# A change to a kernel

A Trainium2 kernel in raw Bass. Each change is traced through the code before it is run; then its result is given, and at the end why.

## The inputs

The reference program's inputs, by name, type and shape:

~~~text
L0_attn_a_x: float32 [16, 256, 128]
L0_attn_a_Wq: float32 [128, 128]
L0_attn_a_bq: float32 [128]
L0_attn_a_Wk: float32 [128, 128]
L0_attn_a_bk: float32 [128]
L0_attn_a_Wv: float32 [128, 128]
L0_attn_a_bv: float32 [128]
L0_attn_a_Wo: float32 [128, 128]
L0_attn_a_bo: float32 [128]
L0_attn_a_rw: float32 [16, 8, 64]
L0_attn_b_Wq: float32 [128, 128]
L0_attn_b_bq: float32 [128]
L0_attn_b_Wk: float32 [128, 128]
L0_attn_b_bk: float32 [128]
L0_attn_b_Wv: float32 [128, 128]
L0_attn_b_bv: float32 [128]
L0_attn_b_Wo: float32 [128, 128]
L0_attn_b_bo: float32 [128]
L0_ffn_wqkv: float32 [2, 128, 1536]
L0_ffn_q_scale: float32 [2, 64]
L0_ffn_k_scale: float32 [2, 64]
L0_ffn_wo: float32 [2, 512, 128]
L0_ffn_ln_g: float32 [2, 128]
L0_ffn_ln_b: float32 [2, 128]
L0_ffn_w1: float32 [2, 128, 682]
L0_ffn_b1: float32 [2, 682]
L0_ffn_w2: float32 [2, 341, 128]
L0_ffn_b2: float32 [2, 128]
~~~

## The kernel

This version passes the check below. Parts that the changes do not touch are left out, as marked.

~~~python
from contextlib import ExitStack, contextmanager
import numpy as np
import concourse.bass as bass
from concourse import mybir
F32 = mybir.dt.float32
F32R = mybir.dt.float32r
BF16 = mybir.dt.bfloat16
ACT = mybir.ActivationFunctionType
ALU = mybir.AluOpType
AX = mybir.AxisListType
P = 128
SEQS, SEQ, DIM = 16, 256, 128
TOK = SEQS * SEQ
PAIR = 2 * SEQ
PAIRS = TOK // PAIR
DEPTH = 2
HEADS, DH, WINDOW = 8, 64, 64
INNER = HEADS * DH
CHUNKS = INNER // P
HID = int(DIM * 4 * 2 / 3)
HID_CHUNKS = [(0, P), (P, P), (2 * P, HID - 2 * P)]
EPS_LN = 1e-5
MASKED = -1e30
SS_SCALE = 2.0 ** 40
SS_BIAS = 2.0 ** -64
NORM_MIN = 1e-24
def rotary_tables():
    half = np.arange(0, DH, 2, dtype=np.float64)
    freq = 1.0 / 10000.0 ** (half / DH)
    t = np.arange(SEQ, dtype=np.float64)
    ang = t[:, None] * freq[None]
    base = (half + 0.4 * DH) / (1.4 * DH)
    scale = base[None] ** ((t - SEQ // 2) / (WINDOW // 2))[:, None]
    two = lambda a: np.concatenate([a, a], 1)
    cos, sin, scale = two(np.cos(ang)), two(np.sin(ang)), two(scale)
    sign = np.where(np.arange(DH) < DH // 2, -1.0, 1.0)[None]
    qk_scale = 8.0
    tabs = np.stack([cos * scale * qk_scale, sign * sin * scale * qk_scale, cos / scale, sign * sin / scale], 1)
    return np.ascontiguousarray(tabs.reshape(2, P, 4, DH).transpose(1, 0, 2, 3)).astype(np.float32)
def window_masks():
    i = np.arange(P)[:, None]
    j = np.arange(P)[None]
    m0 = i - j
    m1 = WINDOW + i % WINDOW - j
    return np.concatenate([np.where((d >= 0) & (d <= WINDOW), 0.0, MASKED) for d in (m0, m1)], 1)
def constants():
    return {
        "c_rot": rotary_tables(),
        "c_mask": window_masks().astype(np.float32),
        "c_ident": np.eye(P, dtype=np.float32),
        "c_cent": (np.eye(P) - 1.0 / DIM).astype(np.float32),
        "c_hm": (np.arange(P)[:, None] // A_F == np.arange(16)[None] // A_DK).astype(np.float32),
        "c_mean": np.full((P, P), 1.0 / DIM, np.float32),
        "c_sel": np.stack([np.arange(P)[:, None] // 16 + 8 * h == np.arange(P)[None] // 8 for h in range(2)], 1).astype(np.float32),
        "c_dm": (np.arange(P)[:, None] % 16 == np.arange(16)[None]).astype(np.float32),
    }
def load_block(nc, K):
    with nc.Block() as block:
        @block.sync
        def _(sp):
# ... lines 61 to 69 stand in the diff
            pool.memset(K.ssb[:], SS_BIAS)
            pool.memset(K.mhalf[:], -0.5)
# ... lines 72 to 78 stand in the diff
                    pe.wait_ge(K.s.xt_out, j - 1)
                for q in range(4):
                    mm = pe.transpose(K.proj[j % 2][:, q * P:(q + 1) * P], K.tok[:, 4 * j + q, :], K.ident[:])
# ... lines 82 to 89 stand in the diff
                dve.tensor_copy(K.X[:, j * PAIR:(j + 1) * PAIR], K.proj[j % 2][:]).then_inc(K.s.xt_out, 1)
def store_block(nc, K):
    with nc.Block() as block:
        @block.vector
        def _(dve):
            for j in range(PAIRS):
                sl = slice(j * PAIR, (j + 1) * PAIR)
                dve.tensor_tensor(K.X[:, sl], K.X[:, sl], K.Y[:, sl], ALU.add).then_inc(K.s.fin_sum, 1)
            for j in range(PAIRS):
                dve.wait_ge(K.s.fin_t, j + 1)
                dve.tensor_copy(K.tok[:, 4 * j:4 * j + 4, :], K.proj[j % 2][:].rearrange("p (q c) -> p q c", c=P)).then_inc(K.s.fin_out, 1)
        @block.tensor
        def _(pe):
            for j in range(PAIRS):
                pe.wait_ge(K.s.fin_sum, j + 1)
                if j >= 2:
                    pe.wait_ge(K.s.fin_out, j - 1)
                for q in range(4):
                    t0 = j * PAIR + q * P
                    mm = pe.transpose(K.proj[j % 2][:, q * P:(q + 1) * P], K.X[:, t0:t0 + P], K.ident[:])
                mm.then_inc(K.s.fin_t, 1)
        @block.sync
        def _(sp):
            out = K.out.rearrange("b (u p) c -> p (b u) c", p=P)
            for j in range(PAIRS):
                sp.wait_ge(K.s.fin_out, j + 1)
                sp.dma_start(out[:, 4 * j:4 * j + 4, :], K.tok[:, 4 * j:4 * j + 4, :]).then_inc(K.s.stored, 16)
            sp.wait_ge(K.s.stored, 16 * PAIRS)
def norm_block(nc, K, n, add_y=False, split=False, layer=None):
    S = K.s
    cent = (K.pt[0], K.pt[1], K.sc[0], K.sc[1])
    var = (K.ss, K.ob)
    pair = lambda p: slice(p * PAIR, (p + 1) * PAIR)
    with nc.Block() as block:
        if layer is not None:
            @block.sync
            def _(sp):
                load_attention_weights(sp, K, layer)
        @block.gpsimd
        def _(pool):
            if add_y:
                for p in range(PAIRS):
                    pool.tensor_tensor(K.X[:, pair(p)], K.X[:, pair(p)], K.Y[:, pair(p)], ALU.add).then_inc(S.ln_add, 1)
            if layer is not None:
                pool.memset(K.hs, 0.0)
                split_attention_weights(pool, K, layer)
        @block.tensor
        def _(pe):
            def centre(p):
                if add_y:
                    pe.wait_ge(S.ln_add, p + 1)
                if p >= 4:
                    pe.wait_ge(S.ln_nrm, PAIRS * n + p - 3)
                pe.matmul(cent[p % 4][:], K.cent_w[:], K.X[:, pair(p)], start=True, stop=True).then_inc(S.ln_cent, 1)
            def variance(p):
                pe.wait_ge(S.ln_sq, PAIRS * n + p + 1)
                if p >= 2:
                    pe.wait_ge(S.ln_log, PAIRS * n + p - 1)
                pe.matmul(var[p % 2][:], K.mean_w[:], K.lnq[:, p % 2], start=True, stop=True).then_inc(S.ln_var, 1)
            centre(0)
            centre(1)
            for p in range(PAIRS):
                if p + 2 < PAIRS:
                    centre(p + 2)
                variance(p)
        @block.scalar
        def _(act):
            act.preload_act_table_set("natural_log_exp_and_others")
            def square(p):
                act.wait_ge(S.ln_cent, PAIRS * n + p + 1)
                if p >= 2:
                    act.wait_ge(S.ln_var, PAIRS * n + p - 1)
                act.activation(K.lnq[:, p % 2], cent[p % 4][:], ACT.Square).then_inc(S.ln_sq, 1)
            def inverse_root(p):
                act.wait_ge(S.ln_var, PAIRS * n + p + 1)
                act.activation(K.lnl[:, p % 2], var[p % 2][:], ACT.Ln, bias=K.eps[:]).then_inc(S.ln_log, 1)
                act.wait_ge(S.ln_log, PAIRS * n + p + 1)
                if p >= 2:
                    act.wait_ge(S.ln_nrm, PAIRS * n + p - 1)
                act.activation(K.lnr[:, p % 2], K.lnl[:, p % 2], ACT.Exp, scale=-0.5).then_inc(S.ln_rstd, 1)
# ... lines 170 to 200 left out
def split_attention_weights(pool, K, n):
# ... lines 202 to 206 left out
    pool.tensor_tensor(K.tab[:], K.rot, K.cols[:].unsqueeze(1).broadcast_to([P, 2, 4, DH]), ALU.mult)
# ... lines 208 to 231 left out
tokens = lambda t: slice(t * P, (t + 1) * P)
# ... lines 233 to 265 left out
def times_cos(dve, K, n, j, w, banks):
# ... lines 267 to 270 left out
    return dve.tensor_tensor(heads(K.m1[:, r, w]), heads(banks[w][:]),
                             K.tab[:, t % 2, 2 * w].unsqueeze(1).broadcast_to([P, HEADS, DH]), ALU.mult)
def times_sin(dve, K, n, j, w, banks):
# ... lines 274 to 277 left out
    return dve.tensor_tensor(halves(K.m2[:, r, w]), halves(banks[w][:])[:, :, ::-1],
                             K.tab[:, t % 2, 2 * w + 1].rearrange("p (a d) -> p a d", a=2).unsqueeze(1).broadcast_to(
# ... lines 280 to 296 left out
    S = K.s
    dve.wait_ge((S.f_h0, S.f_h1)[q % 2], 16 * PAIRS * n + 32 * (q // 2 + 1))
    if q >= 2:
        dve.wait_ge(S.f_v, TILES * n + 4 * (q - 1))
    dve.tensor_copy(K.hhi[:, q % 2], K.hs[:, q % 2]).then_inc(S.f_hi, 1)
def squares(act, K, n, j, banks):
    S = K.s
    for w in range(2):
        act.wait_ge(S.f_q, 2 * TILES * n + 2 * j + w + 1)
        if w == 0 and j >= 1:
            act.wait_ge(S.f_ss, TILES * n + j)
        act.activation(K.sq[:, w], banks[w][:], ACT.Square).then_inc(S.f_sq, 1)
def keep_values(act, K, n, m, bank):
    S = K.s
    q, t = divmod(m, 4)
    act.wait_ge(S.f_v, TILES * n + m + 1)
    if q >= 2 and t == 0:
        act.wait_ge(S.f_pv, TILES * n + 4 * (q - 1))
    act.copy(K.v[:, q % 2, slot(t)], bank[:]).then_inc(S.f_ve, 1)
def keep_queries(act, K, n, j, bank):
    S = K.s
    q, t = divmod(j, 4)
    act.wait_ge(S.f_ttq, TILES * n + j + 1)
    if q >= 2 and t == 0:
        act.wait_ge(S.f_sc, 2 * TILES * n + 8 * (q - 1))
    act.copy(K.qT[:, q % 2, :, tokens(t)], blocks(bank[:])).then_inc(S.f_tq, 1)
def sums(pool, K, n, j):
    S, r = K.s, j % 2
    for w in range(2):
        pool.wait_ge(S.f_m, 2 * TILES * n + 2 * j + w + 1)
        if j >= 2:
            pool.wait_ge((S.f_ttq, S.f_ttk)[w], TILES * n + j - 1)
        pool.tensor_tensor(K.sm[:, r, w], K.m1[:, r, w], K.m2[:, r, w], ALU.add).then_inc(S.f_sum, 1)
def scale(pool, K, n, j):
    S, r = K.s, j % 2
    for w in (1, 0):
        pool.wait_ge(S.f_sum, 2 * TILES * n + 2 * j + w + 1)
        pool.wait_ge(S.f_rn, TILES * n + j + 1)
        pool.tensor_tensor(heads(K.sm[:, r, w]), heads(K.sm[:, r, w]),
                           K.rnt[:, r, w * HEADS:(w + 1) * HEADS].unsqueeze(2).broadcast_to([P, HEADS, DH]),
                           ALU.mult).then_inc(S.f_scl, 1)
def low_parts(pool, K, n, q):
    S = K.s
    pool.wait_ge(S.f_hi, PAIRS * n + q + 1)
    pool.tensor_tensor(K.hlo[:, q % 2], K.hs[:, q % 2], K.hhi[:, q % 2].bitcast(F32), ALU.subtract).then_inc(S.f_lo, 1)
def attention_block(nc, K, n):
    S = K.s
    pt = K.pt
    begin = 0 if n % DEPTH else FIRST
    with nc.Block() as block:
        @block.sync
        def _(sp):
            def middle_values(q):
                b = q % 2
                for s in range(2):
                    sp.wait_ge(S.f_ve, TILES * n + 4 * q + 2 * s + 2)
                    sp.dma_start(K.v[0:64, b, 3 * s + 1], K.v[64:128, b, 3 * s]).then_inc((S.f_vm0, S.f_vm1)[b], 16)
                    sp.dma_start(K.v[64:128, b, 3 * s + 1], K.v[0:64, b, 3 * s + 2]).then_inc((S.f_vm0, S.f_vm1)[b], 16)
            if begin < 0:
                load_shifted(sp, K, n, 0)
                load_shifted(sp, K, n, 1)
            load_mlp_weights(sp, K, n)
            for q in range(PAIRS):
                if q + 2 < PAIRS:
                    load_shifted(sp, K, n, q + 2)
                middle_values(q)
        @block.tensor
        def _(pe):
            def values(m, i):
                if i >= 2:
                    pe.wait_ge(S.f_ot, TILES * n + i - 1)
                elif m >= 1:
                    pe.wait_ge(S.f_ve, TILES * n + m)
                split_product(pe, K, K.ob[:], m // 4, m % 4, 2).then_inc(S.f_v, 1)
            def scores(i):
                p, c = divmod(i, 4)
                b = p % 2
                if c == 0:
                    pe.wait_ge(S.f_tq, TILES * n + 4 * (p + 1))
                    pe.wait_ge(S.f_tk, TILES * n + 4 * (p + 1))
# ... lines 377 to 384 stand in the diff
                        keys = slice(first, s * SEQ + (w + 1) * WINDOW)
                        rows = slice(s * SEQ + w * WINDOW, s * SEQ + (w + 1) * WINDOW)
                        at = s * SEQ + w // 2 * P
                        for e in range(2):
                            r = slice(e * DH, (e + 1) * DH)
                            mm = pe.matmul(K.sc[e][w % 2 * 64:w % 2 * 64 + 64, at:at + keys.stop - keys.start],
                                           K.qT[r, b, c, rows], K.kT[r, b, c, keys], start=False, stop=(s == 1 and w >= 2))
                            if s == 1 and w == 2:
                                mm.then_inc(S.f_sc, 1)
            def turn_probabilities(i):
                for e in range(2):
                    pe.wait_ge(S.f_pn, 2 * TILES * n + 2 * i + e + 1)
                    pe.wait_ge((S.f_tq, S.f_tk)[e], TILES * n + min(i + LEAD, TILES))
                    for k in range(4):
                        mm = pe.transpose(pt[e][:, tokens(k)], K.prob[:, i % 2, e, k], K.ident[:])
                    mm.then_inc(S.f_pt, 1)
            def attend(i):
                p, c = divmod(i, 4)
                b, r = p % 2, i % 2
                if c == 0:
                    pe.wait_ge((S.f_vm0, S.f_vm1)[b], 32 * PAIRS * n + 64 * (p // 2 + 1))
                pe.wait_ge(S.f_p0, TILES * n + i + 1)
                pe.wait_ge(S.f_p1, TILES * n + i + 1)
                pe.wait_ge(S.f_ve, TILES * n + min(i + 5, TILES))
                if i + 5 > TILES:
                    pe.wait_ge(S.f_ot, TILES * n + i)
                for s in range(2):
                    for k, (q0, q1) in enumerate(((0, P), (P, P + 64), (P + 64, SEQ))):
                        for e in range(2):
                            hc = slice((2 * c + e) * DH, (2 * c + e + 1) * DH)
                            blk = 2 * s + min(k, 1)
                            q = slice(0, P) if k == 0 else slice((k - 1) * 64, k * 64)
                            mm = pe.matmul(K.ob[e * DH:(e + 1) * DH, s * SEQ + q0:s * SEQ + q1],
                                           K.v[:, b, 3 * s + k, hc], K.ptb[:, r, e, blk, q], start=True, stop=True)
                mm.then_inc(S.f_pv, 1)
            def turn_tile(i, j, w):
                if i >= 1:
                    pe.wait_ge((S.f_p0, S.f_p1)[w], TILES * n + i)
                elif j >= 1:
                    pe.wait_ge((S.f_tq, S.f_tk)[w], TILES * n + j)
                transposes(pe, K, n, j, w, pt[w])
            def project(i):
                p, c = divmod(i, 4)
                pe.wait_ge(S.f_ot, TILES * n + i + 1)
                if c == 0 and p >= 1:
                    pe.wait_ge(S.f_y, PAIRS * n + p)
                pe.matmul(K.ss[:], K.wo[:, c], K.ot[:, c], start=(c == 0), stop=(c == CHUNKS - 1)).then_inc(S.f_wo, 1)
            for i in range(begin, LAST):
                if 0 <= i + LEAD < TILES:
                    query_key(pe, K, n, i + LEAD, K.proj)
                if 0 <= i < TILES:
                    scores(i)
                if 0 <= i + 3 < TILES:
                    values(i + 3, i)
                if 1 <= i <= TILES:
                    turn_probabilities(i - 1)
                if 2 <= i:
                    project(i - 2)
                if 0 <= i + LEAD - 1 < TILES:
                    turn_tile(i, i + LEAD - 1, 1)
                if 1 <= i <= TILES:
                    attend(i - 1)
                if 0 <= i + LEAD - 1 < TILES:
                    turn_tile(i, i + LEAD - 1, 0)
        @block.vector
        def _(dve):
            def maxima(i):
                for e in range(2):
                    dve.wait_ge(S.f_sc, 2 * TILES * n + 2 * i + e + 1)
                    dve.tensor_reduce(K.nmax[:, e], blocks(K.sc[e][:]), AX.X, ALU.max, negate=True).then_inc(S.f_mx, 1)
            def keep_probabilities(i):
                dve.wait_ge(S.f_pt, 2 * TILES * n + 2 * i + 1)
                if i >= 2:
                    dve.wait_ge(S.f_pv, TILES * n + i - 1)
                dve.tensor_copy(K.ptb[:, i % 2, 0], blocks(pt[0][:])).then_inc(S.f_p0, 1)
            def inverses(i):
                dve.wait_ge(S.f_ex, 2 * TILES * n + 2 * i + 2)
                dve.reciprocal(K.rden[:, i % 2], K.den[:, i % 2]).then_inc(S.f_rd, 1)
            def residual(p):
                sl = slice(p * PAIR, (p + 1) * PAIR)
# ... lines 465 to 490 left out
        def _(act):
            act.preload_act_table_set("natural_log_exp_and_others")
            def exponentials(i):
                r = i % 2
                for e in range(2):
# ... lines 496 to 498 left out
                    for k in range(4):
                        ins = act.activation(K.prob[:, r, e, k], K.sc[e][:, tokens(k)], ACT.Exp,
# ... lines 501 to 536 left out
        def _(pool):
            def normalise(i):
                r = i % 2
                for e in range(2):
                    pool.wait_ge(S.f_rd, TILES * n + i + 1)
                    pool.tensor_tensor(K.prob[:, r, e], K.prob[:, r, e], K.rden[:, r, e].unsqueeze(2).broadcast_to([P, 4, P]),
# ... lines 543 to 558 left out
def mlp_block(nc, K, n):
# ... lines 560 to 562 left out
    cent = (K.pt[0], K.pt[1], K.sc[0], K.sc[1])
    var = (K.ss, K.ob)
    pair = lambda p: slice(p * PAIR, (p + 1) * PAIR)
    with nc.Block() as block:
# ... lines 567 to 579 left out
        def _(pool):
            pool.memset(K.shifted[64:128].rearrange("p (s t) -> p s t", t=SEQ)[:, :, 0:1], 0.0).then_inc(S.g_z, 1)
            if (n + 1) % DEPTH:
# ... lines 583 to 585 left out
                for j in range(LEAD):
# ... lines 587 to 590 left out
                    pool.tensor_tensor(K.rnt[:, j % 2], K.ssc[:], K.mhalf[:].broadcast_to([P, 2 * HEADS]), ALU.pow).then_inc(S.f_rn, 1)
# ... lines 592 to 594 left out
        def _(pe):
# ... lines 596 to 609 left out
            def up(x):
# ... lines 611 to 615 left out
                for side in (1, 0):
                    bank = (K.proj if side else K.sc)[x % 2]
# ... lines 618 to 710 left out
        def _(dve):
# ... lines 712 to 724 left out
            def gate(x):
# ... lines 726 to 731 left out
                dve.scalar_tensor_tensor(K.u[0:hn, x % 2], K.sc[x % 2][0:hn, :], K.colb[0:hn, 2 * m:2 * m + 1],
# ... lines 733 to 770 left out
def linear_attention_block(nc, K, A):
    S = K.s
    d = K.d
    maps = (K.proj[0], K.proj[1], K.sc[0], K.sc[1])
# ... lines 775 to 799 left out
    with nc.Block() as block:
        @block.tensor
        def _(pe):
# ... lines 803 to 806 left out
            def query_key(g, w):
                sl = slice(g * PAIR, (g + 1) * PAIR)
# ... lines 809 to 813 left out
            def values(g):
                pe.wait_ge(S.a_qk, 2 * g + 2)
                for t in range(4):
                    ts = slice(g * PAIR + t * P, g * PAIR + (t + 1) * P)
                    mm = split_product(proj[:, t * P:(t + 1) * P], (K.HI[:, ts], K.LO[:, ts]), (A.w_hi[:, 2], A.w_lo[:, 2]))
                mm.then_inc(S.a_q, 1)
            def feature_maps(g, x):
# ... lines 821 to 824 left out
                def key(kk, u):
                    r = slice(32 * (2 * jp + kk), 32 * (2 * jp + kk + 1))
# ... lines 827 to 832 left out
                for kk in range(2):
                    r = slice(32 * (2 - 2 * jp + kk), 32 * (2 - 2 * jp + kk + 1))
# ... lines 835 to 948 left out
        def _(pool):
            for g in range(PAIRS):
                for x in range(4):
                    a, jp = divmod(x, 2)
                    for kk in range(2):
# ... lines 954 to 956 left out
                        pool.tensor_tensor(part, part, A.eps[:].unsqueeze(2).broadcast_to([P, 2, 256]), ALU.add).then_inc(S.a_ke, 1)
        @block.vector
        def _(dve):
            def keep_values(g):
# ... lines 961 to 963 left out
                dve.tensor_tensor(A.v[:, g % 2, :, :, 0:16], proj[:].rearrange("p (t m d) -> p t m d", t=4, d=16),
                                  A.bv[:].rearrange("p (m d) -> p m d", d=16).unsqueeze(1).broadcast_to([P, 4, A_M, 16]),
# ... lines 966 to 977 left out
            def select(g):
# ... lines 979 to 981 left out
                for r in range(2):
                    ins = dve.tensor_tensor(A.k2[:, :, r, :, 16 * r:16 * r + 16],
                                            kvt[:].rearrange("p (s r c d) -> p s r c d", s=2, r=2, d=16)[:, :, r],
                                            A.hm[:].unsqueeze(1).unsqueeze(1).broadcast_to([P, 2, A_M, 16]), ALU.mult)
# ... lines 986 to 991 left out
            def residual(g):
                sl = slice(g * PAIR, (g + 1) * PAIR)
# ... lines 994 to 1027 left out
def column_attention_block(nc, K, B):
    S = K.s
    d = K.d
    score_banks = (K.proj[0], K.proj[1], K.sc[0], K.sc[1])
# ... lines 1032 to 1061 left out
    bank = lambda g, j: score_banks[j] if g == 0 else K.ob
    with nc.Block() as block:
        @block.sync
        def _(sp):
# ... lines 1066 to 1073 left out
            def load(q):
# ... lines 1075 to 1078 left out
                for r in range(B_ROWS):
                    for tile, at, parts in ((B.ks, 0, (2, 4)), (B.qs, 0, (0, 2)), (B.ks, 2, (2, 4)), (B.qs, 2, (1, 2)), (B.qs, 3, (0, 1))):
                        rows = slice(r * B_STEP + at * B_DH, r * B_STEP + (at + parts[1] - parts[0]) * B_DH)
# ... lines 1082 to 1119 left out
        def _(pe):
            def product(g, j):
                sl = slice(g * PAIR, (g + 1) * PAIR)
# ... lines 1123 to 1127 left out
            def scores(q, G, h):
# ... lines 1129 to 1133 left out
                for n, c in enumerate(B_HALVES[h]):
                    r, at = c // B_PER, c % B_PER * 4 + G
                    rows = slice(r * B_STEP, r * B_STEP + 4 * B_DH)
# ... lines 1137 to 1193 left out
        def _(dve):
# ... lines 1195 to 1218 left out
            def widen(q):
# ... lines 1220 to 1222 left out
                for ah in range(2):
                    src = K.pt[0][:, ah * P:(ah + 1) * P].rearrange("p (c k) -> p c k", k=32)[:, :, 0:4]
                    ins = dve.tensor_tensor(B.z[:, ah].rearrange("p (c k t) -> p c k t", c=4, k=4),
                                            src.unsqueeze(3).broadcast_to([P, 4, 4, B_T]),
                                            B.dm[:].unsqueeze(1).unsqueeze(1).broadcast_to([P, 4, 4, B_T]), ALU.mult)
# ... lines 1228 to 1234 left out
            def residual(q):
                sl = slice(q * SEQ, (q + 1) * SEQ)
# ... lines 1237 to 1276 left out
class Semaphores:
    def __init__(self, new):
        self.const_in = new("const_in")
# ... lines 1280 to 1394 left out
def ffn(nc, K, rep):
    with ExitStack() as ctx:
        def sb(name, shape, dt=F32):
            return ctx.enter_context(nc.sbuf_tensor(f"ffn{rep}_" + name, shape, dt))
        K.wqkv_hi = sb("wqkv_hi", [P, 3, INNER], F32R)
        K.wqkv_lo = sb("wqkv_lo", [P, 3, INNER], F32R)
        K.w1_hi = sb("w1_hi", [P, 6 * P], F32R)[:, 0:2 * HID]
        K.w1_lo = sb("w1_lo", [P, 6 * P], F32R)[:, 0:2 * HID]
        K.wo = sb("wo", [P, CHUNKS, P])
        K.w2 = sb("w2", [P, 3, P])
        K.colb = sb("colb", [P, 6])
        K.cols = sb("cols", [P, 4, DH])
        K.tab = sb("tab", [P, 2, 4, DH])
        K.hhi = sb("hhi", [P, 2, PAIR], F32R)
        K.hlo = sb("hlo", [P, 2, PAIR], F32R)
        K.v = sb("v", [P, 2, 6, INNER])
        K.ss16 = sb("ss16", [P, 2 * HEADS])
        K.ssc = sb("ssc", [P, 2 * HEADS])
        K.lss = sb("lss", [P, 2 * HEADS])
        K.rnt = sb("rnt", [P, 2, 2 * HEADS])
        K.nmax = sb("nmax", [P, 2, 4])
        K.den = sb("den", [P, 2, 2, 4])
        K.rden = sb("rden", [P, 2, 2, 4])
        K.prob = sb("prob", [P, 2, 2, 4, P])
        K.ptb = sb("ptb", [P, 2, 2, 4, P])
        K.ot = sb("ot", [P, CHUNKS, PAIR])
        K.m1, K.m2, K.sm = K.pa, K.pb, K.rsum
        K.sq, K.hs = K.rn[:, 0], K.rn[:, 1]
        K.qT = sb("qT", [P, 2, CHUNKS, PAIR])
        K.kT = sb("kT", [P, 2, CHUNKS, PAIR])
        K.normed, K.shifted = (x[:].rearrange("p b c t -> p (b c t)") for x in (K.qT, K.kT))
        K.stage = K.v[:].rearrange("p a b c -> p (a b c)")
        K.rot = K.stage[:, 3 * INNER:4 * INNER].rearrange("p (a b d) -> p a b d", a=2, b=4)
        K.stage1 = sb("stage1", [P, 2 * HID])
        K.ghi = sb("ghi", [P, 2, PAIR], F32R)
        K.glo = sb("glo", [P, 2, PAIR], F32R)
        K.gl, K.u = (x[:, 0].rearrange("p e k j -> p e (k j)") for x in (K.prob, K.ptb))
        n = rep * DEPTH
        norm_block(nc, K, 2 * rep + 1, layer=n)
        for l in range(DEPTH):
            attention_block(nc, K, n + l)
            mlp_block(nc, K, n + l)
def linear_attention(nc, K):
    with ExitStack() as ctx:
        def sb(name, shape, dt=F32):
            return ctx.enter_context(nc.sbuf_tensor("linear_" + name, shape, dt))
        A = Bag()
        A.w = sb("w", [P, 4, P])
        A.b = sb("b", [P, 3])
        A.eps = sb("eps", [P, 1])
        A.bv = sb("bv", [P, P])
        A.hm = sb("hm", [P, 16])
        A.bd = sb("bd", [P, 4 * A_F])
        A.w_hi = sb("w_hi", [P, 3, P], F32R)
        A.w_lo = sb("w_lo", [P, 3, P], F32R)
        A.q = sb("q", [P, 2, PAIR])
        A.k = sb("k", [P, 2, PAIR])
        A.v = sb("v", [P, 2, 4, A_M, 32])
        A.kp = sb("kp", [P, 4, A_HEADS * A_F])
        A.qp = sb("qp", [P, 2, A_M, PAIR])
        A.kvs = sb("kvs", [P, PAIR])
        A.k2 = sb("k2", [P, 2, 2, A_M, 32])
        A.lnd = sb("lnd", [P, PAIR])
        A.rd = sb("rd", [P, PAIR])
        A.on = sb("on", [P, PAIR])
        linear_attention_block(nc, K, A)
def column_attention(nc, K):
    with ExitStack() as ctx:
        def sb(name, shape, dt=F32):
            return ctx.enter_context(nc.sbuf_tensor("column_" + name, shape, dt))
        B = Bag()
        B.w = sb("w", [P, 4, P])
        B.b = sb("b", [P, 4])
        B.bs = sb("bs", [P, 2])
        B.w_hi = sb("w_hi", [P, 3, P], F32R)
        B.w_lo = sb("w_lo", [P, 3, P], F32R)
        B.full = sb("full", [P, 2, PAIR])
        B.hi = sb("hi", [P, 2, PAIR], F32R)
        B.lo = sb("lo", [P, 2, PAIR], F32R)
        B.qs = sb("qs", [P, 2, B_G, B_RUN], F32R)
        B.ks = sb("ks", [P, 2, B_G, B_RUN], F32R)
        B.kh = sb("kh", [P, 2, B_RUN // B_T, SEQ], F32R)
        B.E = sb("E", [P, 8, 2, SEQ])
        B.nm = sb("nm", [P, 8, 2])
        B.dn = sb("dn", [P, 8, 2])
        B.rd = sb("rd", [P, 4, 4, 2, 4])
        B.r = sb("r", [P, SEQ])
        B.z = sb("z", [P, 2, SEQ])
        B.sel = sb("sel", [P, 2, P])
        B.dm = sb("dm", [P, B_T])
        B.o = sb("o", [P, SEQ])
        B.scr = nc.dram_tensor("qk_parts", [SEQS, B_ROWS, 4, B_DH, B_G, B_RUN], F32, kind="Internal").ap()
        column_attention_block(nc, K, B)
@contextmanager
def split_parts(nc, K, stage):
    with nc.sbuf_tensor(stage + "_HI", [P, TOK], F32R) as K.HI, nc.sbuf_tensor(stage + "_LO", [P, TOK], F32R) as K.LO:
        yield
def build(nc, d, out):
    with ExitStack() as ctx:
        K = Bag()
        K.d, K.out = d, out
        K.s = Semaphores(lambda name: ctx.enter_context(nc.semaphore(name)))
        def sb(name, shape, dt=F32):
            return ctx.enter_context(nc.sbuf_tensor(name, shape, dt))
        def ps(name):
            return ctx.enter_context(nc.psum_tensor(name, [P, 512], F32))
        K.X = sb("X", [P, TOK])
        K.Y = sb("Y", [P, TOK])
# ... lines 1503 to 1509 stand in the diff
        K.ssb = sb("ssb", [P, 1])
        K.mhalf = sb("mhalf", [P, 1])
        K.rsb = sb("rsb", [P, 1])
        K.colp = sb("colp", [P, 3])
        K.rn = sb("rn", [P, 2, 2, PAIR])
        K.pa = sb("pa", [P, 2, 2, PAIR])
        K.pb = sb("pb", [P, 2, 2, PAIR])
        K.rsum = sb("rsum", [P, 2, 2, PAIR])
        K.lnq, K.lnl, K.lnr, K.lnf = K.pb[:, 0], K.pb[:, 1], K.rsum[:, 0], K.rsum[:, 1]
        K.proj = [ps("proj0"), ps("proj1")]
        K.sc = [ps("sc0"), ps("sc1")]
        K.pt = [ps("pt0"), ps("pt1")]
        K.ss, K.ob = ps("ss"), ps("ob")
        load_block(nc, K)
        with split_parts(nc, K, "linear"):
            K.split_n = 0
            norm_block(nc, K, 0, split=True)
            linear_attention(nc, K)
        ffn(nc, K, 0)
        with split_parts(nc, K, "column"):
            K.split_n = 1
            norm_block(nc, K, 2, add_y=True, split=True)
            column_attention(nc, K)
        ffn(nc, K, 1)
        store_block(nc, K)
OUT_SHAPE = (SEQS, SEQ, DIM)
def kernel(**inputs):
    import concourse.bacc as bacc
    from concourse.bass_utils import run_bass_kernel_spmd
    nc = bacc.Bacc("TRN2", target_bir_lowering=False, num_devices=1)
    arrays = {k: np.ascontiguousarray(v) for k, v in inputs.items()} | constants()
    d = {k: nc.dram_tensor(k, a.shape, mybir.dt.from_np(a.dtype), kind="ExternalInput").ap() for k, a in arrays.items()}
    out = nc.dram_tensor("out", OUT_SHAPE, F32, kind="ExternalOutput").ap()
    build(nc, d, out)
    r = run_bass_kernel_spmd(nc, [arrays], core_ids=[0])
    return r.results[0]["out"]
~~~

## The check

Each version is built for the chip and then run in the instruction-level simulator with its race detector on. The run must end, and the outputs must be finite and agree with the reference within bounds. A version can fail by a data race, a semaphore race, a deadlock, NaN or inf, wrong values, a read of memory that it has not written, or a refusal by the build. The simulator fills memory that was never written with NaN and refuses most reads of bytes that still belong to an earlier tile. The race detector takes semaphore waits and drains, with what follows from them, as order. Queue order serves between TensorE's matmuls and transposes, except in the row-tile case below; on another engine it does not order a compute instruction's write after an earlier compute instruction's read, whatever the distance. It also counts as data races, when nothing orders them, two engines on one PSUM bank and 32-partition quadrant, reads included; two matmuls from different row tiles of one tiling mode into one bank and quadrant; and two Pool instructions in which different Q7 cores both read or both write the same 16 partitions, the cores being counted from each operand's start partition. A wait on an engine's compute instruction covers its earlier compute instructions. Most reads of SBUF or PSUM bytes last written under another tensor's name are refused, padding included.

## Change 1, to the kernel above

~~~diff
--- before.py
+++ after.py
@@ -61,9 +61,11 @@
             sp.dma_start(K.ident[:], K.d["c_ident"]).then_inc(K.s.const_in, 16)
             sp.dma_start(K.tok[:], K.d["L0_attn_a_x"].rearrange("b (u p) c -> p (b u) c", p=P)).then_inc(K.s.x_in, 16)
             sp.dma_start(K.rsum[:, 0, 0, 0:2 * P], K.d["c_mask"]).then_inc(K.s.const_in, 16)
+            for r in range(2):
+                sp.dma_start(K.rsum[64 * r:64 * r + 64, 0, 0, 2 * P:4 * P], K.d["c_mask"][64 - 64 * r:128 - 64 * r]).then_inc(K.s.const_in, 16)
             sp.dma_start(K.mean_w[:], K.d["c_mean"]).then_inc(K.s.const_in, 16)
             sp.dma_start(K.cent_w[:], K.d["c_cent"]).then_inc(K.s.const_in, 16)
-            sp.wait_ge(K.s.const_in, 16 * 4)
+            sp.wait_ge(K.s.const_in, 16 * 6)
         @block.gpsimd
         def _(pool):
             pool.memset(K.eps[:], EPS_LN)
@@ -72,7 +74,7 @@
             pool.memset(K.rsb[:], float(20.0 * np.log(2.0)))
         @block.tensor
         def _(pe):
-            pe.wait_ge(K.s.const_in, 16 * 4)
+            pe.wait_ge(K.s.const_in, 16 * 6)
             pe.wait_ge(K.s.x_in, 16)
             for j in range(PAIRS):
                 if j >= 2:
@@ -82,8 +84,8 @@
                 mm.then_inc(K.s.xt_done, 1)
         @block.vector
         def _(dve):
-            dve.wait_ge(K.s.const_in, 16 * 4)
-            dve.tensor_copy(K.mask[:], K.rsum[:, 0, 0, 0:2 * P])
+            dve.wait_ge(K.s.const_in, 16 * 6)
+            dve.tensor_copy(K.mask[:], K.rsum[:, 0, 0].rearrange("p (x k) -> p x k", x=2))
             dve.tensor_copy(K.identb[:], K.ident[:])
             for j in range(PAIRS):
                 dve.wait_ge(K.s.xt_done, j + 1)
@@ -377,8 +379,10 @@
                 for e in range(2):
                     if i >= 1:
                         pe.wait_ge(S.f_ex, 2 * TILES * n + 2 * (i - 1) + e + 1)
-                    pe.matmul(K.sc[e][:].rearrange("p (s k) -> p s k", s=2), K.identb[:],
-                              K.mask[:].unsqueeze(1).broadcast_to([P, 2, 2 * P]), start=True, stop=False)
+                    for g in range(2):
+                        r = slice(64 * (g ^ e), 64 * (g ^ e) + 64)
+                        pe.matmul(K.sc[e][64 * g:64 * g + 64].rearrange("p (s k) -> p s k", s=2), K.identb[r, r],
+                                  K.mask[r, e].unsqueeze(1).broadcast_to([64, 2, 2 * P]), start=True, stop=False)
                 for s in range(2):
                     for w in (1, 0, 3, 2):
                         first = s * SEQ + max(0, w - 1) * WINDOW
@@ -1503,7 +1507,7 @@
         K.tok = K.Y[:].rearrange("p (j c) -> p j c", c=P)
         K.ident = sb("ident", [P, P])
         K.identb = sb("identb", [P, P], BF16)
-        K.mask = sb("mask", [P, 2 * P], BF16)
+        K.mask = sb("mask", [P, 2, 2 * P], BF16)
         K.mean_w = sb("mean_w", [P, P])
         K.cent_w = sb("cent_w", [P, P])
         K.eps = sb("eps", [P, 1])
~~~

### Trace

1. The diff, hunk by hunk.
 - Load block, sync queue: two added DMAs write `K.rsum[64r:64r+64, 0, 0, 2P:4P]` from halves of `c_mask`; the sync wait on `const_in` becomes 16*6.
 - Load block, tensor queue: the `const_in` wait becomes 16*6.
 - Load block, vector queue: the wait becomes 16*6; the copy to `K.mask` now covers all 512 columns, viewed as x=2.
 - `scores`: one 128-row mask matmul per `e` becomes two 64x64 ones, with `r` from `g ^ e`, operands `K.identb[r, r]` and `K.mask[r, e]`, and output half `g` of `K.sc[e]`.
 - `build`: `K.mask` grows from [P, 256] to [P, 2, 256] BF16.

2. Counts on `const_in`. The DMAs that increment it are ident, mask, two halves, `mean_w` and `cent_w`: six, each adding 16, total 96. All three waits ask for 96, the full sum, so no subset of DMAs can meet a wait. `K.tok` uses `x_in`. This closes.

3. Content of the staging rows. `K.rsum` has 512 columns in its last dim, so 2P:4P is 256:512, in bounds. `c_mask` is [128, 256]. For r=0, partitions 0-63 receive `c_mask[64:128]`; for r=1, partitions 64-127 receive `c_mask[0:64]`. The first 256 columns hold the natural mask. The vector copy reads [P, 2, 256] after the wait, and every byte has been written under the name `rsum`. So `mask[:, 0]` is natural and `mask[:, 1]` has its halves swapped. Both the copy's source and its destination are [128, 2, 256] in SBUF, and the cast to BF16 is the one the old copy made.

4. Space: `K.mask` grows by 512 bytes per partition. That is small; the whole total cannot be formed from the printed lines, and nothing points to a shortage.

5. Are the values right? The matmul gives `identb[r, r].T @ mask[r, e]`, so output partition 64g+m receives `mask[r.start+m, e]`.
 - e=0, g=0: r=0:64, giving natural rows 0-63. Right.
 - e=0, g=1: r=64:128, giving natural rows 64-127. Right.
 - e=1, g=0: r=64:128, `mask[64:128, 1]` = `c_mask[0:64]`. Right.
 - e=1, g=1: r=0:64, `mask[0:64, 1]` = `c_mask[64:128]`. Right.
 The diagonal block of `identb` is a 64x64 identity in each case. The moving operand is [64, 2, 256], 512 columns, against an output half of 512 fp32 columns, which is one bank. Operands start at partitions 0 or 64 and agree between stationary and moving, so they are legal.

6. Accumulation bits. Each mask matmul has `start=True`. The Trainium skill's PSUM page says that such a matmul clears the bits over the bank and the quadrants it writes: quadrants 0-1 for g=0, 2-3 for g=1. So g=1 does not clear what g=0 set. The later score matmuls use `start=False` and add. In program order this is right; whether that order is held is the next question.

7. Row tiles of the mask against the scores. The score matmul is `pe.matmul(K.sc[e][w % 2 * 64:w % 2 * 64 + 64, ...], K.qT[r, b, c, rows], K.kT[r, b, c, keys], start=False, ...)` with `r = slice(e * DH, (e + 1) * DH)`. Thus bank `sc[e]` is written by row tile 64e only, in column tiles 0 and 64. K is 64 rows and M is 64 columns: 64x64 mode. The old mask matmul used all 128 rows and columns, a different mode. The new ones are 64x64 as well, the same mode as the scores. Row tile and output half:
 - e=0, g=0: row 0, out 0-63; scores there use row 0. Same row tile.
 - e=0, g=1: row 64, out 64-127; scores there (w=1, 3) use row 0. Different.
 - e=1, g=0: row 64, out 0-63; scores there use row 64. Same.
 - e=1, g=1: row 0, out 64-127; scores there use row 64. Different.
 So the half with g=1 crosses row tiles in both banks.

8. Does anything order the crossing pairs? At i=0 the queue holds four mask matmuls, then s=0, w=1: e=0 writes `sc[0][64:128]` from row 0. The earlier mask e=0, g=1 wrote `sc[0][64:128]` from row 64, all 512 columns. Between the two stand only the e=1 mask matmuls; no wait, and no increment on a mask matmul. At i=1 and i=31 the only extra line is `pe.wait_ge(S.f_ex, ...)`, which sits before each `e`'s masks and covers the previous scores and their exponentials, not the masks just issued. For e=1 the mask g=1 is the last one issued, and s=0, w=1, e=1 follows two matmuls of the queue later, still with no wait. The PSUM page states that different row tiles cannot access one bank at the same time and that software must synchronise them. The check likewise takes queue order between TensorE's matmuls and transposes, except across row tiles of one tiling mode in one bank and quadrant. This pair, same bank, same quadrants 2 and 3, is therefore unordered on every trip.

9. Remaining places. The two masks of one `e` write different quadrants of one bank, so they do not meet each other. Previous scores into `sc[e]` are read by the exponentials, and `f_ex` covers that before the new masks. `K.rsum` is reused as `K.lnr`, `K.lnf` and `K.sm` in later blocks, after the load block's copy. Nothing further was found.

10. Weighing. The values, counts, shapes and bits are sound in program order. The fault is the g=1 mask matmul of either bank, from the row tile opposite to its scores' one, with no semaphore between. It arises in the first `scores(0)` of the first attention block and does not depend on the schedule. The forecast is a data race on a PSUM bank and quadrant.

Verdict before the run: it fails with a data race (chance of passing: 5 in 100).

### Result

The version failed with a data race.

~~~text
PsumBankConflict: PSUM bank conflict (core 0): PE WRITE(sc0) and the earlier PE WRITE(sc0) both use PSUM bank 2, partitions 64-95, and nothing orders them: the earlier instruction is PE instruction #1031 and engine PE is only synchronized with PE instructions through #1023. PSUM collision: two Tensor Engine matmuls from different row tiles (stationary operands at SBUF partitions 64 and 0, tiling mode 64x64) write the same PSUM bank quadrant (partitions 64-127 and 64-127) without ordering. The PE array runs different row tiles of one tiling mode concurrently; on trn2 this is NRT error 1004 (PSUM_COLLISION) at 4 or more fp32 columns per matmul and silently wrong sums at 1-2 columns.
Prior Instruction I-2558 :  PE Matmult out=[dt.float32@sc0_set+32768:[[512, 64], [1, 512]]] in=[dt.bfloat16@mask_set+32768:[[512, 64], [0, 2], [1, 256]], dt.bfloat16@identb_set+8256:[[128, 64], [1, 64]]] start_tensor_calc=True stop_tensor_calc=False tile_size=(64, 64) tile_position=(64, 64) 
Current Instruction I-2561 :  PE Matmult out=[dt.float32@sc0_set+32768:[[512, 64], [1, 128]]] in=[dt.float32@ffn0_kT_set:[[4096, 64], [1, 128]], dt.float32@ffn0_qT_set+64:[[4096, 64], [1, 64]]] start_tensor_calc=False stop_tensor_calc=False tile_size=(64, 64) tile_position=(0, 64) 
~~~

## Trying a fix

Steps 7 and 8 found it. Instruction #1031 (I-2561) is the `s=0, w=1, e=0` score from row 0; I-2558 is the `e=0, g=1` mask from row 64. Each mask must use its scores' row tile, so `e` belongs in `r` and `g ^ e` in the copy index.

~~~diff
--- before.py
+++ after.py
@@ -381,7 +381,7 @@
                         pe.wait_ge(S.f_ex, 2 * TILES * n + 2 * (i - 1) + e + 1)
                     for g in range(2):
-                        r = slice(64 * (g ^ e), 64 * (g ^ e) + 64)
+                        r = slice(64 * e, 64 * e + 64)
                         pe.matmul(K.sc[e][64 * g:64 * g + 64].rearrange("p (s k) -> p s k", s=2), K.identb[r, r],
-                                  K.mask[r, e].unsqueeze(1).broadcast_to([64, 2, 2 * P]), start=True, stop=False)
+                                  K.mask[r, g ^ e].unsqueeze(1).broadcast_to([64, 2, 2 * P]), start=True, stop=False)
                 for s in range(2):
                     for w in (1, 0, 3, 2):
~~~

Bank `sc[e]` now gets masks and scores from row tile 64e alone, where queue order serves. Output half `g` still receives `c_mask` half `g`: `mask[0:64, 0]` and `mask[0:64, 1]` for `e=0`, `mask[64:128, 1]` and `mask[64:128, 0]` for `e=1`. Counts and space stay as they were. The remaining risk is a fault later in the run that the race hid, which seems small, since the waits on `f_ex` are unchanged. Chance of passing: 94 in 100.

The patched version passed the check.

The run confirms that the race is gone and the values agree in the simulator; the patched version was not run on a chip. The patch cures the fault and gives up no part of the change: four 64x64 masks and both staged copies remain. One slip in the try: "Instruction #1031 (I-2561)" is wrong, since the message gives #1031 to the earlier instruction, the mask I-2558. Neither edit was tested alone.

## Why change 1 failed

The rule, in the check's text and on the Trainium skill's PSUM page, is that different row tiles of one tiling mode may not access one bank and quadrant at once; software must order them, and queue order does not serve. Before the change the mask matmul used the full array, another tiling mode, and all score matmuls of a bank came from one row tile.

By the message a chip could be harmed as well: such overlapping writes raise error 1004 at 4 or more fp32 columns, or give silently wrong sums at 1-2 columns. This kernel was not run on a chip.

The trace in hindsight. The forecast was right. Step 7 decided it, by listing the row tile and output half of each mask matmul against its scores; step 8 found no wait that orders them. The message confirms the `e` = 0 pair. The `sc[1]` pair is in no message and was not run by itself.

The patched version bears out steps 2 to 4 in the simulator, on counts, staging and space. It also relies on the two mask copies of step 5, but for `g` = 1 exchanges which bank `sc[e]` each row slice and its copy feed, so the pairing with the banks that step 5 worked out was not itself run to the end.

To carry over. When a full-array TensorE matmul is split into tiles that share a PSUM bank with other matmuls, list the stationary operand's start partition of every writer per bank and quadrant, and wherever two of one tiling mode differ, look for a semaphore wait or a drain that orders them.
